# A change to a kernel

A Trainium2 kernel in raw Bass. Each change is traced through the code before it is run; then its result is given, and at the end why.

## The inputs

From the reference program:

~~~python
kernel_name = 'mk_conv_seq_d2_conv_nchw512_25f242'
~~~

The reference program's inputs, by name, type and shape:

~~~text
x: float32 [8, 512, 32, 32]
L0_conv_gamma: float32 [512]
L0_conv_beta: float32 [512]
L0_conv_w_qkv: float32 [1536, 512]
L0_conv_b_qkv: float32 [1536]
L0_conv_w_proj: float32 [512, 512]
L0_conv_b_proj: float32 [512]
L1_conv_gn_gamma: float32 [512]
L1_conv_gn_beta: float32 [512]
L1_conv_q_w: float32 [512, 512]
L1_conv_q_b: float32 [512]
L1_conv_k_w: float32 [512, 512]
L1_conv_k_b: float32 [512]
L1_conv_v_w: float32 [512, 512]
L1_conv_v_b: float32 [512]
L1_conv_proj_w: float32 [512, 512]
L1_conv_proj_b: float32 [512]
~~~

## The kernel

This version passes the check below. Parts that the changes do not touch are left out, as marked.

~~~python
from contextlib import ExitStack
import concourse.bass as bass
from concourse import mybir
ALU = mybir.AluOpType
ACT = mybir.ActivationFunctionType
AX = mybir.AxisListType
F32 = mybir.dt.float32
F32R = mybir.dt.float32r
P = 128
B, C, N = 8, 512, 1024
HEADS, GROUPS = 8, 32
HD = C // HEADS
KT = C // P
MT = N // P
HALF = 512
NH = N // HALF
PAIRS = HEADS // 2
BLK = 2 * MT
GRP = HALF // P
SCALE0 = float(HD) ** -0.5
SCALE1 = float(C) ** -0.5
EPS0, EPS1 = 1e-5, 1e-6
LOWEST = -3.4028234e38
S_PRE = 2 + MT // 2
S_PAIR = BLK + 2 + KT
S_POST = S_PRE + (PAIRS - 1) * S_PAIR + BLK + KT
S_BATCH = S_POST + KT + MT // 2 + MT
T_PAIR = 2 * BLK
T_POST = PAIRS * T_PAIR
T_BATCH = T_POST + 2 + 2 * MT
O_GN1 = 4 * PAIRS
O_GN0 = O_GN1 + 2
O_PV1 = O_GN0 + 2
O_BATCH = O_PV1 + NH * KT
M_BATCH = PAIRS * BLK + MT
R_BATCH = 4 * PAIRS + NH
G_BATCH = 4 * PAIRS
E_PRE, E_PAIR = 4, 6
E_K1 = E_PRE + (PAIRS - 1) * E_PAIR + 2
E_V1 = E_K1 + KT
E_BATCH = E_V1 + MT // 2
GN_STEPS = NH * KT + 4
assert S_BATCH % 2 == 0 and S_PAIR % 2 == 0 and S_POST % 2 == 0 and T_BATCH % 2 == 0 and O_BATCH % 2 == 0
def attention_blocks(nc, x, wq0, wk0, wv0, wp0, wq1, wk1, wv1, wp1, vectors, ident, gmean, out):
    with ExitStack() as ctx:
        def sb(name, shape, dt=F32):
            return ctx.enter_context(nc.sbuf_tensor(name, shape, dt))
        def sem(name):
            return ctx.enter_context(nc.semaphore(name))
        def dram(name, shape):
            return nc.dram_tensor(name, shape, F32, kind="Internal").ap()
        WQK_D = dram("wqk_split", [PAIRS + 1, P, 2 * KT * 2 * P])
        WV_D = dram("wv_split", [P, 2 * KT * C])
        WP_D = dram("wp_split", [PAIRS, P, 2 * C])
        M1_D = dram("m1_split", [P, 2 * KT * C])
        M2_D = dram("m2_split", [P, 2 * KT * C])
        R_D = dram("inverse_sums", [2, GRP, P])
        base = (nc.sbuf_base + 31) // 32 * 32
        sb("arena", [P, 5 * KT * N])
        def at(name, shape, k, dt=F32):
            return nc.alloc_sbuf_tensor_at(name, shape, dt, offset=base + 4 * k)
# ... lines 62 to 66 left out
        xn = at("xn", [P, 2, KT, N], 3 * KT * N, F32R)
        w_raw = at("w_raw", [P, 4, KT, C], 3 * KT * N)
        y = sb("y", [P, KT, N])
        kq = sb("kq", [P, 8, N], F32R)
# ... lines 71 to 73 left out
        wqk = sb("wqk", [P, 2, KT, 2 * P], F32R)
        wp = sb("wp", [P, 2, C], F32R)
# ... lines 76 to 97 left out
        sps = [ctx.enter_context(nc.psum_tensor(f"sps{i}", [P, N], F32)) for i in range(2)]
        tps = [ctx.enter_context(nc.psum_tensor(f"tps{i}", [P, HALF], F32)) for i in range(2)]
        ops = [ctx.enter_context(nc.psum_tensor(f"ops{i}", [P, HALF], F32)) for i in range(2)]
        BQ0, BK0, BV0, BP0, G0, BE0, BQ1, BK1, BV1, BP1, G1, BE1 = range(12)
        KB1, TWC, BO0, BO1 = range(4)
        ptv = pt[:].rearrange("p (l m n) -> p l m n", l=2, m=MT)
        wbig = [pt[:, i * 2 * KT * C:(i + 1) * 2 * KT * C].rearrange("p (l k n) -> p l k n", l=2, k=KT)
                for i in range(2)]
# ... lines 106 to 111 left out
        LOW, HIGH = slice(0, HD), slice(HD, P)
        own = (LOW, HIGH)
        other = (HIGH, LOW)
        s_ready = [sem("s_ready0"), sem("s_ready1")]
        s_free = [sem("s_free0"), sem("s_free1")]
# ... lines 117 to 119 left out
        o_ready = [sem("o_ready0"), sem("o_ready1")]
        o_done = sem("o_done")
# ... lines 122 to 132 left out
        ev_hi = sem("ev_hi")
        first_head = sem("first_head")
        k_dup = sem("k_dup")
# ... lines 136 to 142 left out
        gn_lo = sem("gn_lo")
# ... lines 144 to 146 left out
        wp_in = sem("wp_in")
# ... lines 148 to 159 left out
        p_one = sem("p_one")
        def s_unit(b, u):
            return u % 2, b * (S_BATCH // 2) + u // 2
        def s_pair(b, p, j):
            return j % 2, b * (S_BATCH // 2) + p * (S_PAIR // 2) + (S_PRE + j) // 2
        def o_unit(b, u):
            return u % 2, b * (O_BATCH // 2) + 1 + u // 2
        def o_count(b, u):
            return b * O_BATCH + 2 + u + 1 + 2
        block = ctx.enter_context(nc.Block())
        def halves(t):
            return [t[:, :, h * C:(h + 1) * C] for h in range(2)]
        def split_place(t):
            return t.rearrange("p (l k n) -> p l k n", l=2, k=KT)
# ... lines 174 to 182 left out
        QK_OUT, W_OUT = 2 * 16 * (PAIRS + 1), 16 * (PAIRS + 2)
        @block.sync
        def _(sp):
            def load(dst, w, n):
                sp.dma_start(dst, w.rearrange("(k p) n -> p k n", p=P)).then_inc(w_in[n], 16)
# ... lines 188 to 208 left out
            def store_whole(n, dst, sem):
                sp.dma_start(dst, split[n].bitcast(F32).rearrange("p l k n -> p (l k n)")).then_inc(sem, 16)
# ... lines 211 to 224 left out
            def spread_inverse(c, slot):
                sp.wait_ge(rb_free, c + 1)
                sp.wait_ge(inv_done, c + 1)
                sp.dma_start(R_D[slot].rearrange("g p -> p g"), rinv[:, slot, :],
                             allow_slow_non_contiguous=True).then_inc(r_mid, 16)
                sp.wait_ge(r_mid, 16 * (c + 1))
                src = R_D[slot].rearrange("g p -> (g p)").rearrange("(a n) -> a n", a=1)
                sp.dma_start(rb[:, slot, :], src.broadcast_to([P, HALF])).then_inc(r_in, 16)
            def after_qk(k_unit, q_unit, weights):
                sp.wait_ge(s_free[k_unit[0]], k_unit[1] + 2)
                for t in range(2, 6):
                    a, z = own[t % 2], other[t % 2]
                    sp.dma_start(kq[z, t, :].bitcast(F32), kq[a, t, :].bitcast(F32)).then_inc(k_dup, 16)
                sp.wait_ge(s_ready[q_unit[0]], q_unit[1] + 1)
                sp.dma_start(wqkf, weights).then_inc(wqk_in, 16)
            with sp.Fori(0, B) as b:
# ... lines 241 to 244 left out
                with sp.Fori(0, PAIRS - 1) as p:
                    for g in range(4):
                        spread_inverse(b * R_BATCH + p * 4 + g, g % 2)
                    after_qk(s_pair(b, p, BLK), s_pair(b, p, BLK + 3), WQK_D[p + 2])
                    proj = s_pair(b, p, BLK + 1 + KT)
                    sp.wait_ge(s_ready[proj[0]], proj[1] + 1)
                    sp.dma_start(wpf, WP_D[p + 1]).then_inc(wp_in, 16)
                for g in range(4):
                    spread_inverse(b * R_BATCH + 4 * (PAIRS - 1) + g, g % 2)
                pv = o_unit(b, O_GN1 - 2)
                sp.wait_ge(o_ready[pv[0]], pv[1] + 1)
                sp.dma_start(pt[:, 0:2 * KT * C].bitcast(F32), M1_D).then_inc(m_in, 16)
                sp.dma_start(pt[:, 2 * KT * C:].bitcast(F32), M2_D).then_inc(m_in, 16)
                pv = o_unit(b, O_GN1 - 1)
                sp.wait_ge(y_set, b * KT + KT)
                sp.wait_ge(o_ready[pv[0]], pv[1] + 1)
                sp.dma_start(xin[:], x[bass.ds(following, 1)].rearrange("b p k n -> (b p) k n")).then_inc(x_in, 16)
                proj = s_unit(b, S_POST - 1)
                sp.wait_ge(s_ready[proj[0]], proj[1] + 1)
                sp.dma_start(wpf, WP_D[0]).then_inc(wp_in, 16)
                for h in range(NH):
                    spread_inverse(b * R_BATCH + 4 * PAIRS + h, h)
                    for c in range(KT):
                        if h == NH - 1 and c == KT - 1:
                            bank, n = o_unit(b, O_BATCH - 1)
                            sp.wait_ge(o_ready[bank], n + 1)
                            sp.dma_start(wvf, WV_D).then_inc(wv_in, 16)
                        sp.wait_ge(o_done, o_count(b, O_PV1 + h * KT + c))
                        cols = slice(h * HALF, (h + 1) * HALF)
                        sp.dma_start(out[b, :, c, cols], y[:, c, cols]).then_inc(y_out, 16)
# ... lines 275 to 280 left out
        def _(pe):
            mm = nc.tensor.matmul
            def by_vector(dst, w, col):
                for c in range(KT):
                    for k in range(KT):
                        ins = mm(dst[:, c:c + 1], w[:, k, c * P:(c + 1) * P], vec[:, col, k:k + 1],
                                 start=k == 0, stop=k == KT - 1)
                return ins
            def product(left, right):
                for c in range(KT):
                    for k in range(KT):
                        ins = mm(sps[c // 2][:, c % 2 * HALF:(c % 2 + 1) * HALF],
                                 left[:, k, c * P:(c + 1) * P], right[:, k, :], start=k == 0, stop=k == KT - 1)
                    ins.then_inc(p_mm, 1)
            def s_take(unit):
                pe.wait_ge(s_free[unit[0]], unit[1] + 1)
                return sps[unit[0]]
            def split_mm(dst, left, right):
                n = len(left)
                for k in range(n):
                    for i, (a, w) in enumerate(((0, 0), (0, 1), (1, 0))):
                        ins = mm(dst, left[k][a], right[k][w], start=k == 0 and i == 0,
                                 stop=k == n - 1 and i == 2)
                return ins
            def cut(t, lo, hi):
                return [[t[:, l, k, lo:hi] for l in range(2)] for k in range(KT)]
            def gn_matmul(b, which, u, i):
                bank, n = o_unit(b, u + i)
                pe.wait_ge(o_done, o_count(b, u + i) - 2)
                pe.wait_ge(gn_stat, b * (2 * (KT + 1)) + which * (KT + 1) + KT + i)
                src = mv[:, :, 0] if i == 0 else gs[:, 1, :]
                mm(ops[bank][:, 0:KT], gm[:], src, start=True, stop=True).then_inc(o_ready[bank], 1)
            def two_halves(units, left, right, arrival=None):
                dsts = [s_take(unit) for unit in units]
                for k in range(KT):
                    if arrival is not None:
                        pe.wait_ge(gn_lo, arrival + k + 1)
                    for n, (unit, dst) in enumerate(zip(units, dsts)):
                        for h in range(2):
                            for i, (a, w) in enumerate(((0, 0), (0, 1), (1, 0))):
                                last = mm(dst[:, h * HALF:(h + 1) * HALF], left(n, h, k, a), right(h, k, w),
                                          start=k == 0 and i == 0, stop=k == KT - 1 and i == 2)
                        if k == KT - 1:
                            last.then_inc(s_ready[unit[0]], 1)
            def v_units(b, first, w):
                for m in range(0, MT, 2):
                    two_halves([s_unit(b, first + m // 2)], lambda n, h, k, a: xn[:, a, k, (m + h) * P:(m + h + 1) * P],
                               lambda h, k, l: w[:, l, k, :])
            def channel_units(units, w, los, arrival=None):
                two_halves(units, lambda n, h, k, a: w[:, a, k, los[n]:los[n] + P],
                           lambda h, k, l: xn[:, l, k, h * HALF:(h + 1) * HALF], arrival)
            def scores0(unit, i):
                head, m = i // MT, i % MT
                dst = s_take(unit)
                for h in range(NH):
                    for l in range(2):
                        last = mm(dst[:, h * HALF:(h + 1) * HALF], kq[:, head, m * P:(m + 1) * P],
                                  kq[:, 2 + 2 * l + head, h * HALF:(h + 1) * HALF], start=l == 0, stop=l == 1)
                last.then_inc(s_ready[unit[0]], 1)
            def transposes(t, unit, i):
                pe.wait_ge(s_free[unit[0]], unit[1] + 2)
                for h in range(2):
                    pe.wait_ge(t_done, t + h + 1)
                    for j in range(4):
                        last = nc.tensor.transpose(tps[h][:, j * P:(j + 1) * P],
                                                   pr[:, i % 2, (4 * h + j) * P:(4 * h + j + 1) * P], idn[:])
                    last.then_inc(t_ready[h], 1)
            def pv0(b, p, g, tiles, blocks=range(GRP)):
                lo, hi = blocks[0] * P, blocks[-1] * P + P
                if tiles[0] == 0:
                    if g % 2 == 0:
                        pe.wait_ge(vp_done, b * HEADS + p * 2 + (g // 2 + 1))
                    pe.wait_ge(o_done, b * O_BATCH + p * 4 + (2 + g + 1))
                    pe.wait_ge(t_done, b * T_BATCH + p * T_PAIR + (2 * (GRP * g + blocks[-1] + 1) + 2))
                head = g // 2
                for m in tiles:
                    for l in range(2):
                        last = mm(ops[g % 2][:, lo:hi], vp[:, m, head * P:(head + 1) * P],
                                  pts[g % 2][l][:, m, lo:hi],
                                  start=m == 0 and l == 0, stop=m == MT - 1 and l == 1)
                if tiles[-1] == MT - 1 and blocks[-1] == GRP - 1:
                    last.then_inc(o_ready[g % 2], 1)
            def projection(b, p, h, units):
                pe.wait_ge(o_split, b * G_BATCH + p * 4 + (h + 3 + 1))
                for j, unit in enumerate(units):
                    dst = s_take(unit)
                    for c in range(2):
                        t = 2 * j + c
                        last = split_mm(dst[:, c * HALF:(c + 1) * HALF],
                                        [[wp[:, l, t * P:(t + 1) * P] for l in range(2)]],
                                        [[kq[:, 6 + l, h * HALF:(h + 1) * HALF] for l in range(2)]])
                    last.then_inc(s_ready[unit[0]], 1)
            def pair(b, p, unit_of, more):
                pe.wait_ge(k_dup, b * (64 * PAIRS) + p * 64 + 64)
                scores0(unit_of(0), 0)
                scores0(unit_of(1), 1)
                for i in range(BLK):
                    if i + 2 < BLK:
                        scores0(unit_of(i + 2), i + 2)
                    transposes(b * T_BATCH + p * T_PAIR + 2 * i, unit_of(i), i)
                    if i >= GRP:
                        shares = (0, 3, 6, 8, 8) if i >= BLK - GRP else (0, 2, 4, 6, 8)
                        if shares[i % GRP] < shares[i % GRP + 1]:
                            pv0(b, p, i // GRP - 1, range(shares[i % GRP], shares[i % GRP + 1]))
                if more:
                    pe.wait_ge(wqk_in, b * (16 * PAIRS) + p * 16 + 48)
                    channel_units([unit_of(BLK)], wqk, (P,))
                    pe.wait_ge(wp_in, b * (16 * PAIRS) + p * 16 + 16)
                    projection(b, p, 0, (unit_of(BLK + 1), unit_of(BLK + 2)))
                    pv0(b, p, 3, range(MT))
                    channel_units([unit_of(BLK + 3)], wqk, (0,))
                    projection(b, p, 1, (unit_of(BLK + 4), unit_of(BLK + 5)))
                else:
                    pv0(b, p, 3, range(MT), range(GRP // 2))
                    pv0(b, p, 3, range(MT), range(GRP // 2, GRP))
                    pe.wait_ge(wp_in, b * (16 * PAIRS) + p * 16 + 16)
                    projection(b, p, 0, (unit_of(BLK), unit_of(BLK + 1)))
                    projection(b, p, 1, (unit_of(BLK + 2), unit_of(BLK + 3)))
            pe.wait_ge(w_in[M1], 32)
            product(wk1_raw, wq1_raw)
            pe.wait_ge(c_in, 16 * 3)
# ... lines 402 to 417 left out
            with pe.Fori(0, B) as b:
                pe.wait_ge(p_vec, 7 + 2 * KT)
                pe.wait_ge(wqk_in, b * (16 * PAIRS) + 32)
                channel_units([s_unit(b, 0), s_unit(b, 1)], wqk, (P, 0), b * (2 * KT))
                pe.wait_ge(wv_in, b * 16 + 16)
                v_units(b, 2, wbig[0])
                with pe.Fori(0, PAIRS - 1) as p:
                    pair(b, p, lambda j: s_pair(b, p, j), True)
                pair(b, PAIRS - 1, lambda j: s_unit(b, S_PRE + (PAIRS - 1) * S_PAIR + j), False)
                gn_matmul(b, 1, O_GN1, 0)
                gn_matmul(b, 1, O_GN1, 1)
                pe.wait_ge(m_in, b * 32 + 32)
                for c in range(0, KT, 2):
                    channel_units([s_unit(b, S_POST + c), s_unit(b, S_POST + c + 1)], wbig[0],
                                  (c * P, c * P + P), b * (2 * KT) + KT if c == 0 else None)
                for h in range(NH):
                    pe.wait_ge(t_done, b * T_BATCH + (T_POST + h + 1))
                    split_mm(tps[h][:], cut(tw, 0, P), cut(xn, h * HALF, (h + 1) * HALF)).then_inc(t_ready[h], 1)
                v_units(b, S_POST + KT, wbig[1])
                def scores1(i):
                    unit = s_unit(b, S_POST + KT + MT // 2 + i)
                    dst = s_take(unit)
                    for h in range(NH):
                        last = split_mm(dst[:, h * HALF:(h + 1) * HALF], cut(xn, i * P, (i + 1) * P),
                                        [[kq[:, l * KT + k, h * HALF:(h + 1) * HALF] for l in range(2)]
                                         for k in range(KT)])
                    last.then_inc(s_ready[unit[0]], 1)
# ... lines 445 to 474 left out
        def _(act):
            def hi_of(dst, src, bias, sem, scale=1.0):
                nc.scalar.activation(dst, src, ACT.Identity, bias=bias, scale=scale).then_inc(sem, 1)
            def group_norm(b, src, which):
                act.wait_ge(gn_coef, b * 2 + (which + 1))
                for k in range(KT):
                    hi_of(xn[:, 0, k, :], src[:, k, :], gs[:, 3, k:k + 1], gn_hi, gs[:, 6, k:k + 1])
            def filled(unit):
                act.wait_ge(s_ready[unit[0]], unit[1] + 1)
                return sps[unit[0]]
            def exp(i, m, unit, free):
                act.wait_ge(maxed, m + 1)
                if free is not None:
                    act.wait_ge(t_ready[1], free)
                nc.scalar.activation(pr[:, i % 2, :], sps[unit[0]][:], ACT.Exp, bias=nmax[:, i % 4:i % 4 + 1],
                                     accum_out=rsum[:, i // GRP % 2, i % GRP:i % GRP + 1]).then_inc(s_free[unit[0]], 1)
            def p_hi(t, i, buf):
                for h in range(2):
                    act.wait_ge(t_ready[h], t + 1)
                    dst = pts[buf][0][:, 4 * h:4 * h + 4, i % GRP * P:(i % GRP + 1) * P]
                    nc.scalar.activation(dst, tps[h][:].rearrange("p (m n) -> p m n", m=4),
                                         ACT.Identity, bias=0.0).then_inc(hi_done, 1)
            def move(b, p, g):
                e = g // 2
                act.wait_ge(o_ready[g % 2], b * (O_BATCH // 2) + p * 2 + (1 + g // 2 + 1))
                act.wait_ge(o_done, b * O_BATCH + p * 4 + (2 + g + 2))
                nc.scalar.activation(otmp[own[e], :], ops[g % 2][other[e], :], ACT.Identity,
                                     bias=0.0).then_inc(o_moved, 1)
            def v_hi(p, e):
                src = v32x[:, :, p, e] if isinstance(p, int) else v32[:, :, bass.ds(p * 2 * HD + e * HD, HD)]
                nc.scalar.activation(vpx[:, :, 3 * e, :], src, ACT.Identity, bias=0.0).then_inc(ev_hi, 1)
            def qk_hi(unit, slot, col, p):
                src = filled(unit)
                for e in range(2):
                    bias = vec[own[e], col, p:p + 1] if isinstance(p, int) else vec[own[e], col, bass.ds(p, 1)]
                    hi_of(kq[own[e], slot + e, :], src[own[e], :], bias, ev_hi)
            def pair(b, p, unit_of, more):
                tn = b * (T_BATCH // 2) + p * BLK
                m = b * M_BATCH + p * BLK
                exp(0, m, unit_of(0), None)
                exp(1, m + 1, unit_of(1), None)
                for i in range(BLK):
                    g = i // GRP
                    if i % GRP == 0:
                        act.wait_ge(o_ready[g % 2], b * (O_BATCH // 2) + p * 2 + (1 + g // 2))
                    if i == GRP:
                        act.wait_ge(y_set, b * KT + KT)
                    if i == BLK - 1:
                        move(b, p, 2)
                    p_hi(tn + i, i, g % 2)
                    if i + 2 < BLK:
                        exp(i + 2, m + i + 2, unit_of(i + 2), tn + i + 1)
                    if i >= 2 * GRP and i % GRP == 0:
                        move(b, p, g - 2)
                    if i in (0, GRP):
                        v_hi(p, i // GRP)
                if more:
                    qk_hi(unit_of(BLK), 2, BK0, p + 1)
                move(b, p, 3)
                act.wait_ge(rb_free, b * R_BATCH + p * 4 + (3 + 3))
                cols = slice(HALF, 2 * HALF)
                nc.scalar.activation(kq[own[1], 6, cols], osum[own[1], :], ACT.Identity, bias=0.0).then_inc(o3_hi, 1)
                if more:
                    qk_hi(unit_of(BLK + 3), 0, BQ0, p + 1)
            def merged_hi(n, done, k):
                act.wait_ge(p_mm, done + k + 1)
                nc.scalar.activation(split[n][:, 0, k, :], sps[k // 2][:, k % 2 * HALF:(k % 2 + 1) * HALF],
                                     ACT.Identity, bias=0.0, scale=scales.get(n, 1.0)).then_inc(w_hi[n], 1)
            for k in range(KT):
                if k == 0:
                    act.wait_ge(c_in, 16 * 3)
                merged_hi(M1, 0, k)
            act.wait_ge(x_in, 16)
# ... lines 548 to 596 left out
        def _(dve):
# ... lines 598 to 606 left out
            def lo_part(n, k, src, sem, by=1):
                dve.wait_ge(w_hi[n], k + 1)
                op.scalar_tensor_tensor(out=split[n][:, 1, k, :], in0=src, scalar=scales.get(n, 1.0),
                                        in1=split[n][:, 0, k, :].bitcast(F32), op0=ALU.mult,
                                        op1=ALU.subtract).then_inc(sem, by)
            def split_weight(n):
                dve.wait_ge(w_in[n], 16)
                for k in range(KT):
                    op.tensor_scalar(split[n][:, 0, k, :], raw[n][:, k, :], scales.get(n, 1.0), None,
                                     ALU.mult).then_inc(w_hi[n], 1)
                    if n == WV0:
                        lo_part(n, k, raw[n][:, k, :], wv_in, 16 // KT)
                    else:
                        lo_part(n, k, raw[n][:, k, :], w_lo[n])
            def split_merged(n, ks):
                for k in ks:
                    lo_part(n, k, sps[k // 2][:, k % 2 * HALF:(k % 2 + 1) * HALF],
                            s_free[k // 2] if n == M2 and k % 2 == 1 else w_lo[n])
# ... lines 625 to 637 left out
            def filled(unit):
                dve.wait_ge(s_ready[unit[0]], unit[1] + 1)
                return sps[unit[0]]
            def gn_stats(src, k, h):
                op.bn_stats(bst[:, k, h, :], src[:, k, h * HALF:(h + 1) * HALF]).then_inc(gn_step, 1)
            def gn_mean(b, which):
                dve.wait_ge(gn_step, b * (2 * GN_STEPS) + (which * GN_STEPS + NH * KT))
                op.memset(spare[:, 6:7], 0.0)
                for k in range(KT):
                    op.bn_aggr(mv[:, k, :], bst[:, k, :, :].rearrange("p h s -> p (h s)")).then_inc(gn_stat, 1)
# ... lines 648 to 658 left out
            def gn_variance(b, u, eps):
                bank, n = o_unit(b, u + 1)
                dve.wait_ge(o_ready[bank], n + 1)
                op.tensor_scalar(gs[:, 5, :], ops[bank][:, 0:KT], eps, None, ALU.add).then_inc(o_done, 1)
            def gn_coefficients(b, which, u, gamma, beta):
                step0 = b * (2 * GN_STEPS) + (which * GN_STEPS + NH * KT)
                dve.wait_ge(gn_pow, b * 2 + (which + 1))
                op.tensor_tensor(gs[:, 6, :], gs[:, 7, :], vec[:, gamma, :], ALU.mult).then_inc(gn_step, 1)
                dve.wait_ge(o_done, o_count(b, u))
                dve.wait_ge(gn_step, step0 + 3)
                op.tensor_tensor(gs[:, 4, :], gs[:, 2, :], gs[:, 6, :], ALU.mult).then_inc(gn_step, 1)
                dve.wait_ge(gn_step, step0 + 4)
                op.tensor_tensor(gs[:, 3, :], vec[:, beta, :], gs[:, 4, :], ALU.subtract).then_inc(gn_coef, 1)
                dve.wait_ge(gn_coef, b * 2 + (which + 1))
            def gn_apply(b, which, src, k):
                done = b * (2 * KT) + (which * KT + k)
                if k >= 2:
                    dve.wait_ge(gn_lo, done - 1)
                op.tensor_scalar(pr[:, k % 2, :], src[:, k, :], gs[:, 6, k:k + 1], gs[:, 3, k:k + 1],
                                 ALU.mult, ALU.add).then_inc(gn_val, 1)
                dve.wait_ge(gn_val, done + 1)
                dve.wait_ge(gn_hi, done + 1)
                op.tensor_tensor(xn[:, 1, k, :], pr[:, k % 2, :], xn[:, 0, k, :].bitcast(F32),
                                 ALU.subtract).then_inc(gn_lo, 1)
            def lo_of(dst, src, bias, hi, sem):
                op.scalar_tensor_tensor(out=dst, in0=src, scalar=bias, in1=hi.bitcast(F32), op0=ALU.add,
                                        op1=ALU.subtract).then_inc(sem, 1)
            def vec_of(col, e, p):
                return vec[own[e], col, p:p + 1] if isinstance(p, int) else vec[own[e], col, bass.ds(p, 1)]
            def k_lo(unit, e0, p):
                src = filled(unit)
                for e in range(2):
                    dve.wait_ge(ev_hi, e0 + e + 1)
                    lo_of(kq[own[e], 4 + e, :], src[own[e], :], vec_of(BK0, e, p), kq[own[e], 2 + e, :],
                          s_free[unit[0]] if e else first_head)
            def q_lo(unit, e0, p):
                src = filled(unit)
                for e in range(2):
                    dve.wait_ge(ev_hi, e0 + e + 1)
                    lo_of(kq[other[e], e, :], src[own[e], :], vec_of(BQ0, e, p), kq[own[e], e, :],
                          s_free[unit[0]] if e else first_head)
            def v_lo(e0, p, e):
                src = v32x[:, :, p, e] if isinstance(p, int) else v32[:, :, bass.ds(p * 2 * HD + e * HD, HD)]
                dve.wait_ge(ev_hi, e0 + 1)
                op.tensor_tensor(vpx[:, :, 1 + e, :], src, vpx[:, :, 3 * e, :].bitcast(F32),
                                 ALU.subtract).then_inc(vp_done, 1)
            def row_max(unit, m, i):
                src = filled(unit)
                op.tensor_reduce(out=nmax[:, i % 4:i % 4 + 1], in_=src[:], axis=AX.X, op=ALU.max,
                                 negate=True).then_inc(maxed, 1)
            def p_lo_part(m, i, buf):
                for h in range(2):
                    dve.wait_ge(hi_done, m * 2 + h + 1)
                    cols = slice(i % GRP * P, (i % GRP + 1) * P)
                    hi, lo = (t[:, 4 * h:4 * h + 4, cols] for t in pts[buf])
                    op.tensor_tensor(lo, tps[h][:].rearrange("p (m n) -> p m n", m=4), hi.bitcast(F32),
                                     ALU.subtract).then_inc(t_done, 1)
            def inverse(unit, i, sent=None):
                if sent is not None:
                    dve.wait_ge(r_mid, sent)
                dve.wait_ge(s_free[unit[0]], unit[1] + 2)
                slot = i // GRP % 2
                op.reciprocal(rinv[:, slot, :], rsum[:, slot, :]).then_inc(inv_done, 1)
            def joined(b, p, g):
                e = g // 2
                c = b * G_BATCH + p * 4 + g
                dve.wait_ge(o_moved, c + 1)
                dve.wait_ge(o_split, c + 1)
                op.tensor_tensor(osum[own[e], :], ops[g % 2][own[e], :], otmp[own[e], :], ALU.add).then_inc(o_done, 1)
            def add_projection(h, j, unit):
                cols = slice(h * HALF, (h + 1) * HALF)
                src = filled(unit)
                two = y[:, 2 * j:2 * j + 2, cols]
                op.tensor_tensor(two, src[:].rearrange("p (c n) -> p c n", c=2), two, ALU.add).then_inc(s_free[unit[0]], 1)
            def added_stats(h, j, unit):
                dve.wait_ge(s_free[unit[0]], unit[1] + 2)
                for c in range(2):
                    gn_stats(y, 2 * j + c, h)
            def pair(b, p, unit_of, more):
                m = b * M_BATCH + p * BLK
                row_max(unit_of(0), m, 0)
                row_max(unit_of(1), m + 1, 1)
                for i in range(BLK):
                    if i + 2 < BLK:
                        row_max(unit_of(i + 2), m + i + 2, i + 2)
                    if i > 2 * GRP and i % GRP == 1:
                        joined(b, p, i // GRP - 2)
                    if i == BLK - 1:
                        joined(b, p, 2)
                    if i in (1, GRP + 1):
                        v_lo(b * E_BATCH + p * E_PAIR + (E_PRE + i // GRP), p, i // GRP)
                    if i % GRP == GRP - 1:
                        g = i // GRP
                        inverse(unit_of(i), i, b * (16 * R_BATCH) + p * 64 + 16 * (g - 1) if g >= 2 else None)
                    p_lo_part(m + i, i, i // GRP % 2)
                dve.wait_ge(y_set, b * KT + KT)
                e0 = b * E_BATCH + p * E_PAIR + (E_PRE + 2)
                if more:
                    k_lo(unit_of(BLK), e0, p + 1)
                    add_projection(0, 0, unit_of(BLK + 1))
                    add_projection(0, 1, unit_of(BLK + 2))
                joined(b, p, 3)
                w, cols = own[1], slice(HALF, 2 * HALF)
                dve.wait_ge(o_done, b * O_BATCH + p * 4 + (2 + 3 + 3))
                dve.wait_ge(r_in, b * (16 * R_BATCH) + p * 64 + 64)
                op.tensor_tensor(osum[w, :], osum[w, :], rb[w, 1, :], ALU.mult).then_inc(rb_free, 1)
                if not more:
                    add_projection(0, 0, unit_of(BLK))
                dve.wait_ge(rb_free, b * R_BATCH + p * 4 + (3 + 3))
                dve.wait_ge(o3_hi, b * PAIRS + p + 1)
                op.tensor_tensor(kq[w, 7, cols], osum[w, :], kq[w, 6, cols].bitcast(F32), ALU.subtract).then_inc(o_split, 1)
                if more:
                    q_lo(unit_of(BLK + 3), e0 + 2, p + 1)
                    add_projection(1, 0, unit_of(BLK + 4))
                    add_projection(1, 1, unit_of(BLK + 5))
                else:
                    add_projection(0, 1, unit_of(BLK + 1))
                    added_stats(0, 0, unit_of(BLK))
                    add_projection(1, 0, unit_of(BLK + 2))
                    add_projection(1, 1, unit_of(BLK + 3))
                    added_stats(0, 1, unit_of(BLK + 1))
                    added_stats(1, 0, unit_of(BLK + 2))
                    added_stats(1, 1, unit_of(BLK + 3))
            dve.wait_ge(x_in, 16)
            for k in range(KT):
                for h in range(NH):
# ... lines 785 to 805 left out
            dve.wait_ge(p_mm, 2 * KT + 3)
            op.tensor_tensor(der[:, BO1, :], tps[0][:, 0:KT], vec[:, BP1, :], ALU.add).then_inc(p_vec, 1)
            with dve.Fori(0, B) as b:
                k_lo(s_unit(b, 0), b * E_BATCH, 0)
                q_lo(s_unit(b, 1), b * E_BATCH + 2, 0)
                with dve.Fori(0, PAIRS - 1) as p:
                    pair(b, p, lambda j: s_pair(b, p, j), True)
                pair(b, PAIRS - 1, lambda j: s_unit(b, S_PRE + (PAIRS - 1) * S_PAIR + j), False)
                gn_mean(b, 1)
# ... lines 815 to 835 left out
                def row_max1(i):
                    unit = s_unit(b, S_POST + KT + MT // 2 + i)
                    src = filled(unit)
                    op.memset(spare[:, 7:8], 0.0)
                    op.tensor_tensor_reduce(out=src[:], in0=src[:], in1=trow[:], scale=1.0, scalar=LOWEST,
                                            op0=ALU.add, op1=ALU.max,
                                            accum_out=rmax[:, i % 4:i % 4 + 1]).then_inc(raw_max, 1)
                    dve.wait_ge(raw_max, b * MT + i + 1)
                    op.tensor_scalar(nmax[:, i % 4:i % 4 + 1], rmax[:, i % 4:i % 4 + 1], -1.0, None,
                                     ALU.mult).then_inc(maxed, 1)
# ... lines 846 to 892 left out
        def _(pool):
            op = nc.gpsimd
            def group_norm(b, u):
                pool.wait_ge(o_done, o_count(b, u + 1))
                op.tensor_tensor(gs[:, 7, :], gs[:, 5, :], expo[:], ALU.pow).then_inc(gn_pow, 1)
            def pair(b, p):
                for g in range(3):
                    c = b * (3 * PAIRS) + p * 3 + g
                    w = own[g // 2]
                    cols = slice(g % 2 * HALF, (g % 2 + 1) * HALF)
                    pool.wait_ge(o_done, b * O_BATCH + p * 4 + (2 + g + 3))
                    pool.wait_ge(r_in, b * (16 * R_BATCH) + p * 64 + 16 * (g + 1))
                    op.tensor_tensor(kq[w, 6, cols], osum[w, :], rb[w, g % 2, :], ALU.mult).then_inc(o_hi, 1)
                    pool.wait_ge(o_hi, c + 1)
                    op.tensor_tensor(osum[w, :], osum[w, :], rb[w, g % 2, :], ALU.mult).then_inc(rb_free, 1)
                    pool.wait_ge(rb_free, b * R_BATCH + p * 4 + (g + 3))
                    op.tensor_tensor(kq[w, 7, cols], osum[w, :], kq[w, 6, cols].bitcast(F32),
                                     ALU.subtract).then_inc(o_split, 1)
            pool.wait_ge(p_one, 2)
            for n, s in enumerate((o_split, rb_free, rb_free)):
                op.memset(pspare[:, n:n + 1], 0.0).then_inc(s, 1)
# ... lines 914 to 920 left out
def kernel(**inputs):
# ... lines 922 to 925 left out
    def arr(name):
        return _np.asarray(inputs[name])
    def column(a):
        return _np.ascontiguousarray(a.reshape(-1, P).T)
# ... lines 930 to 942 left out
    for name, a in given.items():
        a = _np.ascontiguousarray(a)
        arrays[f"in_{name}"] = a
        args[name] = nc.dram_tensor(f"in_{name}", a.shape, _mybir.dt.from_np(a.dtype), kind="ExternalInput").ap()
    args["out"] = nc.dram_tensor("out_x", (B, P, KT, N), _mybir.dt.float32, kind="ExternalOutput").ap()
# ... lines 948 to 952 left out
~~~

## The check

Each version is built for the chip and then run in the instruction-level simulator with its race detector on. The run must end, and the outputs must be finite and agree with the reference within bounds. A version can fail by a data race, a semaphore race, a deadlock, NaN or inf, wrong values, a read of memory that it has not written, or a refusal by the build. The simulator fills memory that was never written with NaN and refuses most reads of bytes that still belong to an earlier tile.

## Change 1, to the kernel above

~~~diff
--- before.py
+++ after.py
@@ -22,13 +22,14 @@
 EPS0, EPS1 = 1e-5, 1e-6
 LOWEST = -3.4028234e38
 S_PRE = 2 + MT // 2
-S_PAIR = BLK + 2 + KT
-S_POST = S_PRE + (PAIRS - 1) * S_PAIR + BLK + KT
+S_PAIR = BLK + 2
+S_POST = S_PRE + (PAIRS - 1) * S_PAIR + BLK
 S_BATCH = S_POST + KT + MT // 2 + MT
 T_PAIR = 2 * BLK
 T_POST = PAIRS * T_PAIR
 T_BATCH = T_POST + 2 + 2 * MT
-O_GN1 = 4 * PAIRS
+O_PAIR = 4 + NH * KT
+O_GN1 = O_PAIR * PAIRS
 O_GN0 = O_GN1 + 2
 O_PV1 = O_GN0 + 2
 O_BATCH = O_PV1 + NH * KT
@@ -164,6 +165,10 @@
             return j % 2, b * (S_BATCH // 2) + p * (S_PAIR // 2) + (S_PRE + j) // 2
         def o_unit(b, u):
             return u % 2, b * (O_BATCH // 2) + 1 + u // 2
+        def o_pair(b, p, u):
+            return u % 2, b * (O_BATCH // 2) + p * (O_PAIR // 2) + (1 + u // 2)
+        def o_pair_count(b, p, u):
+            return b * O_BATCH + p * O_PAIR + (2 + u + 1 + 2)
         def o_count(b, u):
             return b * O_BATCH + 2 + u + 1 + 2
         block = ctx.enter_context(nc.Block())
@@ -245,22 +250,22 @@
                 with sp.Fori(0, PAIRS - 1) as p:
                     for g in range(4):
                         spread_inverse(b * R_BATCH + p * 4 + g, g % 2)
-                    after_qk(s_pair(b, p, BLK), s_pair(b, p, BLK + 3), WQK_D[p + 2])
-                    proj = s_pair(b, p, BLK + 1 + KT)
-                    sp.wait_ge(s_ready[proj[0]], proj[1] + 1)
+                    after_qk(s_pair(b, p, BLK), s_pair(b, p, BLK + 1), WQK_D[p + 2])
+                    proj = o_pair(b, p, O_PAIR - 1)
+                    sp.wait_ge(o_ready[proj[0]], proj[1] + 1)
                     sp.dma_start(wpf, WP_D[p + 1]).then_inc(wp_in, 16)
                 for g in range(4):
                     spread_inverse(b * R_BATCH + 4 * (PAIRS - 1) + g, g % 2)
-                pv = o_unit(b, O_GN1 - 2)
+                pv = o_unit(b, (PAIRS - 1) * O_PAIR + 2)
                 sp.wait_ge(o_ready[pv[0]], pv[1] + 1)
                 sp.dma_start(pt[:, 0:2 * KT * C].bitcast(F32), M1_D).then_inc(m_in, 16)
                 sp.dma_start(pt[:, 2 * KT * C:].bitcast(F32), M2_D).then_inc(m_in, 16)
-                pv = o_unit(b, O_GN1 - 1)
+                pv = o_unit(b, (PAIRS - 1) * O_PAIR + 3)
                 sp.wait_ge(y_set, b * KT + KT)
                 sp.wait_ge(o_ready[pv[0]], pv[1] + 1)
                 sp.dma_start(xin[:], x[bass.ds(following, 1)].rearrange("b p k n -> (b p) k n")).then_inc(x_in, 16)
-                proj = s_unit(b, S_POST - 1)
-                sp.wait_ge(s_ready[proj[0]], proj[1] + 1)
+                proj = o_unit(b, O_GN1 - 1)
+                sp.wait_ge(o_ready[proj[0]], proj[1] + 1)
                 sp.dma_start(wpf, WP_D[0]).then_inc(wp_in, 16)
                 for h in range(NH):
                     spread_inverse(b * R_BATCH + 4 * PAIRS + h, h)
@@ -310,25 +315,27 @@
                 pe.wait_ge(gn_stat, b * (2 * (KT + 1)) + which * (KT + 1) + KT + i)
                 src = mv[:, :, 0] if i == 0 else gs[:, 1, :]
                 mm(ops[bank][:, 0:KT], gm[:], src, start=True, stop=True).then_inc(o_ready[bank], 1)
-            def two_halves(units, left, right, arrival=None):
+            def two_halves(units, left, right, order):
                 dsts = [s_take(unit) for unit in units]
-                for k in range(KT):
+                for n, k, arrival in order:
                     if arrival is not None:
-                        pe.wait_ge(gn_lo, arrival + k + 1)
-                    for n, (unit, dst) in enumerate(zip(units, dsts)):
-                        for h in range(2):
-                            for i, (a, w) in enumerate(((0, 0), (0, 1), (1, 0))):
-                                last = mm(dst[:, h * HALF:(h + 1) * HALF], left(n, h, k, a), right(h, k, w),
-                                          start=k == 0 and i == 0, stop=k == KT - 1 and i == 2)
-                        if k == KT - 1:
-                            last.then_inc(s_ready[unit[0]], 1)
+                        pe.wait_ge(gn_lo, arrival)
+                    for h in range(2):
+                        for i, (a, w) in enumerate(((0, 0), (0, 1), (1, 0))):
+                            last = mm(dsts[n][:, h * HALF:(h + 1) * HALF], left(n, h, k, a), right(h, k, w),
+                                      start=k == 0 and i == 0, stop=k == KT - 1 and i == 2)
+                    if k == KT - 1:
+                        last.then_inc(s_ready[units[n][0]], 1)
             def v_units(b, first, w):
                 for m in range(0, MT, 2):
                     two_halves([s_unit(b, first + m // 2)], lambda n, h, k, a: xn[:, a, k, (m + h) * P:(m + h + 1) * P],
-                               lambda h, k, l: w[:, l, k, :])
-            def channel_units(units, w, los, arrival=None):
+                               lambda h, k, l: w[:, l, k, :], [(0, k, None) for k in range(KT)])
+            def channel_units(units, w, los, order):
                 two_halves(units, lambda n, h, k, a: w[:, a, k, los[n]:los[n] + P],
-                           lambda h, k, l: xn[:, l, k, h * HALF:(h + 1) * HALF], arrival)
+                           lambda h, k, l: xn[:, l, k, h * HALF:(h + 1) * HALF], order)
+            def channel_unit(unit, w, lo, arrival=None):
+                channel_units([unit], w, (lo,), [(0, k, None if arrival is None else arrival + k + 1)
+                                                 for k in range(KT)])
             def scores0(unit, i):
                 head, m = i // MT, i % MT
                 dst = s_take(unit)
@@ -350,7 +357,7 @@
                 if tiles[0] == 0:
                     if g % 2 == 0:
                         pe.wait_ge(vp_done, b * HEADS + p * 2 + (g // 2 + 1))
-                    pe.wait_ge(o_done, b * O_BATCH + p * 4 + (2 + g + 1))
+                    pe.wait_ge(o_done, b * O_BATCH + p * O_PAIR + (2 + g + 1))
                     pe.wait_ge(t_done, b * T_BATCH + p * T_PAIR + (2 * (GRP * g + blocks[-1] + 1) + 2))
                 head = g // 2
                 for m in tiles:
@@ -360,20 +367,14 @@
                                   start=m == 0 and l == 0, stop=m == MT - 1 and l == 1)
                 if tiles[-1] == MT - 1 and blocks[-1] == GRP - 1:
                     last.then_inc(o_ready[g % 2], 1)
-            def projection(b, p, h, units):
+            def projection(b, p, h):
                 pe.wait_ge(o_split, b * G_BATCH + p * 4 + (h + 3 + 1))
-                for j, unit in enumerate(units):
-                    dst = s_take(unit)
-                    for c in range(2):
-                        t = 2 * j + c
-                        last = split_mm(dst[:, c * HALF:(c + 1) * HALF],
-                                        [[wp[:, l, t * P:(t + 1) * P] for l in range(2)]],
-                                        [[kq[:, 6 + l, h * HALF:(h + 1) * HALF] for l in range(2)]])
-                    last.then_inc(s_ready[unit[0]], 1)
+                for c in range(KT):
+                    u = 4 + h * KT + c
+                    pe.wait_ge(o_done, o_pair_count(b, p, u) - 2)
+                    split_mm(ops[u % 2][:], [[wp[:, l, c * P:(c + 1) * P] for l in range(2)]],
+                             [[kq[:, 6 + l, h * HALF:(h + 1) * HALF] for l in range(2)]]).then_inc(o_ready[u % 2], 1)
             def pair(b, p, unit_of, more):
-                pe.wait_ge(k_dup, b * (64 * PAIRS) + p * 64 + 64)
-                scores0(unit_of(0), 0)
-                scores0(unit_of(1), 1)
                 for i in range(BLK):
                     if i + 2 < BLK:
                         scores0(unit_of(i + 2), i + 2)
@@ -384,18 +385,20 @@
                             pv0(b, p, i // GRP - 1, range(shares[i % GRP], shares[i % GRP + 1]))
                 if more:
                     pe.wait_ge(wqk_in, b * (16 * PAIRS) + p * 16 + 48)
-                    channel_units([unit_of(BLK)], wqk, (P,))
-                    pe.wait_ge(wp_in, b * (16 * PAIRS) + p * 16 + 16)
-                    projection(b, p, 0, (unit_of(BLK + 1), unit_of(BLK + 2)))
+                    channel_unit(unit_of(BLK), wqk, P)
+                    channel_unit(unit_of(BLK + 1), wqk, 0)
                     pv0(b, p, 3, range(MT))
-                    channel_units([unit_of(BLK + 3)], wqk, (0,))
-                    projection(b, p, 1, (unit_of(BLK + 4), unit_of(BLK + 5)))
+                    pe.wait_ge(k_dup, b * (64 * PAIRS) + p * 64 + 128)
+                    q_unit = unit_of(BLK + 1)
+                    pe.wait_ge(s_free[q_unit[0]], q_unit[1] + 2)
+                    scores0(unit_of(BLK + 2), 0)
+                    scores0(unit_of(BLK + 3), 1)
                 else:
                     pv0(b, p, 3, range(MT), range(GRP // 2))
                     pv0(b, p, 3, range(MT), range(GRP // 2, GRP))
-                    pe.wait_ge(wp_in, b * (16 * PAIRS) + p * 16 + 16)
-                    projection(b, p, 0, (unit_of(BLK), unit_of(BLK + 1)))
-                    projection(b, p, 1, (unit_of(BLK + 2), unit_of(BLK + 3)))
+                pe.wait_ge(wp_in, b * (16 * PAIRS) + p * 16 + 16)
+                projection(b, p, 0)
+                projection(b, p, 1)
             pe.wait_ge(w_in[M1], 32)
             product(wk1_raw, wq1_raw)
             pe.wait_ge(c_in, 16 * 3)
@@ -418,18 +421,25 @@
             with pe.Fori(0, B) as b:
                 pe.wait_ge(p_vec, 7 + 2 * KT)
                 pe.wait_ge(wqk_in, b * (16 * PAIRS) + 32)
-                channel_units([s_unit(b, 0), s_unit(b, 1)], wqk, (P, 0), b * (2 * KT))
+                channel_unit(s_unit(b, 0), wqk, P, b * (2 * KT))
+                channel_unit(s_unit(b, 1), wqk, 0)
                 pe.wait_ge(wv_in, b * 16 + 16)
                 v_units(b, 2, wbig[0])
+                pe.wait_ge(k_dup, b * (64 * PAIRS) + 64)
+                scores0(s_unit(b, S_PRE), 0)
+                scores0(s_unit(b, S_PRE + 1), 1)
                 with pe.Fori(0, PAIRS - 1) as p:
                     pair(b, p, lambda j: s_pair(b, p, j), True)
                 pair(b, PAIRS - 1, lambda j: s_unit(b, S_PRE + (PAIRS - 1) * S_PAIR + j), False)
                 gn_matmul(b, 1, O_GN1, 0)
                 gn_matmul(b, 1, O_GN1, 1)
                 pe.wait_ge(m_in, b * 32 + 32)
-                for c in range(0, KT, 2):
-                    channel_units([s_unit(b, S_POST + c), s_unit(b, S_POST + c + 1)], wbig[0],
-                                  (c * P, c * P + P), b * (2 * KT) + KT if c == 0 else None)
+                arrival = b * (2 * KT) + KT
+                channel_units([s_unit(b, S_POST), s_unit(b, S_POST + 1)], wbig[0], (0, P),
+                              [(0, 0, arrival + 1), (1, 0, None), (0, 1, arrival + 2), (1, 1, None),
+                               (0, 2, arrival + 3), (0, 3, arrival + 4), (1, 2, None), (1, 3, None)])
+                for c in range(2, KT):
+                    channel_unit(s_unit(b, S_POST + c), wbig[0], c * P)
                 for h in range(NH):
                     pe.wait_ge(t_done, b * T_BATCH + (T_POST + h + 1))
                     split_mm(tps[h][:], cut(tw, 0, P), cut(xn, h * HALF, (h + 1) * HALF)).then_inc(t_ready[h], 1)
@@ -496,8 +506,8 @@
                                          ACT.Identity, bias=0.0).then_inc(hi_done, 1)
             def move(b, p, g):
                 e = g // 2
-                act.wait_ge(o_ready[g % 2], b * (O_BATCH // 2) + p * 2 + (1 + g // 2 + 1))
-                act.wait_ge(o_done, b * O_BATCH + p * 4 + (2 + g + 2))
+                act.wait_ge(o_ready[g % 2], b * (O_BATCH // 2) + p * (O_PAIR // 2) + (1 + g // 2 + 1))
+                act.wait_ge(o_done, b * O_BATCH + p * O_PAIR + (2 + g + 2))
                 nc.scalar.activation(otmp[own[e], :], ops[g % 2][other[e], :], ACT.Identity,
                                      bias=0.0).then_inc(o_moved, 1)
             def v_hi(p, e):
@@ -516,7 +526,7 @@
                 for i in range(BLK):
                     g = i // GRP
                     if i % GRP == 0:
-                        act.wait_ge(o_ready[g % 2], b * (O_BATCH // 2) + p * 2 + (1 + g // 2))
+                        act.wait_ge(o_ready[g % 2], b * (O_BATCH // 2) + p * (O_PAIR // 2) + (1 + g // 2))
                     if i == GRP:
                         act.wait_ge(y_set, b * KT + KT)
                     if i == BLK - 1:
@@ -530,12 +540,11 @@
                         v_hi(p, i // GRP)
                 if more:
                     qk_hi(unit_of(BLK), 2, BK0, p + 1)
+                    qk_hi(unit_of(BLK + 1), 0, BQ0, p + 1)
                 move(b, p, 3)
                 act.wait_ge(rb_free, b * R_BATCH + p * 4 + (3 + 3))
                 cols = slice(HALF, 2 * HALF)
                 nc.scalar.activation(kq[own[1], 6, cols], osum[own[1], :], ACT.Identity, bias=0.0).then_inc(o3_hi, 1)
-                if more:
-                    qk_hi(unit_of(BLK + 3), 0, BQ0, p + 1)
             def merged_hi(n, done, k):
                 act.wait_ge(p_mm, done + k + 1)
                 nc.scalar.activation(split[n][:, 0, k, :], sps[k // 2][:, k % 2 * HALF:(k % 2 + 1) * HALF],
@@ -725,19 +734,16 @@
                 dve.wait_ge(o_moved, c + 1)
                 dve.wait_ge(o_split, c + 1)
                 op.tensor_tensor(osum[own[e], :], ops[g % 2][own[e], :], otmp[own[e], :], ALU.add).then_inc(o_done, 1)
-            def add_projection(h, j, unit):
-                cols = slice(h * HALF, (h + 1) * HALF)
-                src = filled(unit)
-                two = y[:, 2 * j:2 * j + 2, cols]
-                op.tensor_tensor(two, src[:].rearrange("p (c n) -> p c n", c=2), two, ALU.add).then_inc(s_free[unit[0]], 1)
-            def added_stats(h, j, unit):
-                dve.wait_ge(s_free[unit[0]], unit[1] + 2)
-                for c in range(2):
-                    gn_stats(y, 2 * j + c, h)
+            def add_projection(b, p, h, c):
+                bank, n = o_pair(b, p, 4 + h * KT + c)
+                there = y[:, c, h * HALF:(h + 1) * HALF]
+                dve.wait_ge(o_ready[bank], n + 1)
+                op.tensor_tensor(there, ops[bank][:], there, ALU.add).then_inc(o_done, 1)
+            def added_stats(b, p, h, c):
+                dve.wait_ge(o_done, o_pair_count(b, p, 4 + h * KT + c))
+                gn_stats(y, c, h)
             def pair(b, p, unit_of, more):
                 m = b * M_BATCH + p * BLK
-                row_max(unit_of(0), m, 0)
-                row_max(unit_of(1), m + 1, 1)
                 for i in range(BLK):
                     if i + 2 < BLK:
                         row_max(unit_of(i + 2), m + i + 2, i + 2)
@@ -755,30 +761,33 @@
                 e0 = b * E_BATCH + p * E_PAIR + (E_PRE + 2)
                 if more:
                     k_lo(unit_of(BLK), e0, p + 1)
-                    add_projection(0, 0, unit_of(BLK + 1))
-                    add_projection(0, 1, unit_of(BLK + 2))
+                    q_lo(unit_of(BLK + 1), e0 + 2, p + 1)
                 joined(b, p, 3)
                 w, cols = own[1], slice(HALF, 2 * HALF)
-                dve.wait_ge(o_done, b * O_BATCH + p * 4 + (2 + 3 + 3))
+                dve.wait_ge(o_done, b * O_BATCH + p * O_PAIR + (2 + 3 + 3))
                 dve.wait_ge(r_in, b * (16 * R_BATCH) + p * 64 + 64)
                 op.tensor_tensor(osum[w, :], osum[w, :], rb[w, 1, :], ALU.mult).then_inc(rb_free, 1)
-                if not more:
-                    add_projection(0, 0, unit_of(BLK))
+                if more:
+                    row_max(unit_of(BLK + 2), m + BLK, 0)
+                else:
+                    add_projection(b, p, 0, 0)
                 dve.wait_ge(rb_free, b * R_BATCH + p * 4 + (3 + 3))
                 dve.wait_ge(o3_hi, b * PAIRS + p + 1)
                 op.tensor_tensor(kq[w, 7, cols], osum[w, :], kq[w, 6, cols].bitcast(F32), ALU.subtract).then_inc(o_split, 1)
                 if more:
-                    q_lo(unit_of(BLK + 3), e0 + 2, p + 1)
-                    add_projection(1, 0, unit_of(BLK + 4))
-                    add_projection(1, 1, unit_of(BLK + 5))
-                else:
-                    add_projection(0, 1, unit_of(BLK + 1))
-                    added_stats(0, 0, unit_of(BLK))
-                    add_projection(1, 0, unit_of(BLK + 2))
-                    add_projection(1, 1, unit_of(BLK + 3))
-                    added_stats(0, 1, unit_of(BLK + 1))
-                    added_stats(1, 0, unit_of(BLK + 2))
-                    added_stats(1, 1, unit_of(BLK + 3))
+                    add_projection(b, p, 0, 0)
+                for c in range(1, KT):
+                    add_projection(b, p, 0, c)
+                    if more and c == 1:
+                        row_max(unit_of(BLK + 3), m + BLK + 1, 1)
+                for c in range(KT):
+                    add_projection(b, p, 1, c)
+                    if not more and c > 0:
+                        added_stats(b, p, 0, c - 1)
+                if not more:
+                    added_stats(b, p, 0, KT - 1)
+                    for c in range(KT):
+                        added_stats(b, p, 1, c)
             dve.wait_ge(x_in, 16)
             for k in range(KT):
                 for h in range(NH):
@@ -808,6 +817,8 @@
             with dve.Fori(0, B) as b:
                 k_lo(s_unit(b, 0), b * E_BATCH, 0)
                 q_lo(s_unit(b, 1), b * E_BATCH + 2, 0)
+                row_max(s_unit(b, S_PRE), b * M_BATCH, 0)
+                row_max(s_unit(b, S_PRE + 1), b * M_BATCH + 1, 1)
                 with dve.Fori(0, PAIRS - 1) as p:
                     pair(b, p, lambda j: s_pair(b, p, j), True)
                 pair(b, PAIRS - 1, lambda j: s_unit(b, S_PRE + (PAIRS - 1) * S_PAIR + j), False)
@@ -900,7 +911,7 @@
                     c = b * (3 * PAIRS) + p * 3 + g
                     w = own[g // 2]
                     cols = slice(g % 2 * HALF, (g % 2 + 1) * HALF)
-                    pool.wait_ge(o_done, b * O_BATCH + p * 4 + (2 + g + 3))
+                    pool.wait_ge(o_done, b * O_BATCH + p * O_PAIR + (2 + g + 3))
                     pool.wait_ge(r_in, b * (16 * R_BATCH) + p * 64 + 16 * (g + 1))
                     op.tensor_tensor(kq[w, 6, cols], osum[w, :], rb[w, g % 2, :], ALU.mult).then_inc(o_hi, 1)
                     pool.wait_ge(o_hi, c + 1)
~~~

### Trace

1. The hunks, in order.
- Constants: S_PAIR = 18, S_POST = 6+54+16 = 76, S_BATCH = 92, O_PAIR = 12, O_GN1 = 48, O_GN0 = 50, O_PV1 = 52, O_BATCH = 60. All asserted sums are even.
- New helpers `o_pair` and `o_pair_count`.
- sync: the q unit becomes BLK+1. `wpf` reload and x/M loads wait on `o_ready` with new unit numbers.
- PE `two_halves`: takes an explicit order; `channel_unit` added.
- PE `pv0`: the `o_done` stride becomes O_PAIR.
- PE `projection`: writes `ops[u % 2]` instead of `sps`.
- PE `pair`: the first two score units move to the end of the previous pair, and before the loop for p=0.
- ACT: strides; Q's `qk_hi` before `move(3)`.
- DVE: `add_projection` per c from `ops`, stats per c, `row_max` of the first two units moved likewise.
- Pool: the `o_done` stride.

2. `sps` numbering. Does unit 18 of pair p equal unit 0 of pair p+1? `s_pair` gives bank 0, index 46b+9p+12; the next pair's j=0 gives 46b+9(p+1)+3, the same. For the last pair, j=0..15 covers units 60..75 and S_POST = 76 follows without a gap. `s_take(76)` asks `s_free[0]` for the release of unit 74, which is `exp(14)`. The chain is whole.

3. `ops` numbering. `o_count` says unit u leaves `o_done` at u+5. `pv0` asks 12p+g+3, the release of unit g-2 of that pair. For pair 1, g=0, this is 15, which is unit 10 of pair 0, a projection on bank 0. `projection` asks `o_pair_count(b, p, u) - 2`: u=4 wants 12p+7 (`joined(2)`), u=5 wants 12p+8 (`joined(3)`), u=11 wants 12p+14 (the add of u=9). DVE increments in the order joined 0..3, then h=0 c=0..3, then h=1 c=0..3, so each threshold names the right unit. `o_ready[bank]` after unit u stands at 30b+6p+2+u//2, and `add_projection` waits for n+1, that value. `gn_matmul` at unit 48 waits for unit 46's release. Numbers agree.

4. PSUM sharing. Can PE overwrite `ops[0]` at u=4 while ACT still reads it in `move(2)`? `joined(2)` waits `o_moved` before it increments `o_done`, and PE waits on that increment, so both readers are finished. Output [128, 512] fp32 is one 2 KiB bank, with start on the first of three matmuls. `add_projection` takes one PSUM and one SBUF tensor, within the Trainium skill's limit of one PSUM input for VectorE.

5. Q and K for the early scores. `scores0(unit_of(BLK + 2), 0)` reads K halves in slots 2..5 and Q in slots 0 and 1. K: the k_dup wait is 256b+64p+128. The duplicates for pair 0 are the first 64 and pair p+1's bring the total to 64p+128, so every one has landed. The DMAs themselves waited on `s_free` of the K unit, from `k_lo` e=1, itself behind `ev_hi`. Q: `pe.wait_ge(s_free[q_unit[0]], q_unit[1] + 2)` is the release by `q_lo` e=1, which waited on both `ev_hi` counts of ACT. Does `q_lo` with e0+2 match ACT's new order? ACT does two v, two K, two Q; e0 = 6b-batch base + E_PRE+2, so K takes e0+1, e0+2 and Q e0+3, e0+4. It matches.

6. For p=0 of a batch, the extra `s_free` wait is absent. `v_units` took unit 3, which waits for unit 1's release, the Q unit. PE has passed that before `scores0(s_unit(b, S_PRE), 0)`, and `k_dup` ≥ 256b+64 stands ahead.

7. Are old K/Q overwritten too soon? ACT writes them after `s_ready` of units BLK and BLK+1. PE issued the sixteenth `scores0` before these, and the Trainium skill states matmuls complete in program order. The same argument covers `wqk`: SP reloads after `s_ready` of the Q unit, now the later of the two readers.

8. Cyclic waits at a pair's end, p=0. PE: K (needs exp 14's release), Q (exp 15's), `pv0(3)` (`joined(1)`, t_done), k_dup, scores 18 and 19, projections. SP: spread g=3 needs rb_free 4 (two initial, pool g=0 and 1) and `inverse` at i=15, then the duplicates after `k_lo`. DVE: `k_lo`, `q_lo`, `joined(3)` (needs `move(3)` and pool's g=2 split), r_in 64, multiply, `row_max(18)`. That row_max needs scores 18, which need k_dup and Q release, both earlier in DVE's order. Then rb_free 6, o3_hi, the split, adds. ACT's `move(3)` needs `pv0(3)`, which precedes k_dup, scores 18 and 19 and the projections on PE. Then u=6 needs the add of u=4, which follows DVE's split; that split needs rb_free 6 and ACT's o3_hi. No edge returns.

9. Next pair on ACT: `exp(0)`, `exp(1)`, then `o_ready[0]` ≥ 30b+6(p+1)+1, meaning all six even units of pair p. Their adds precede DVE's next loop and need nothing more of ACT; `row_max(19)` after add (0,1) needs scores 19, issued before the projections. It drains. The wait is also stronger than needed for `pts[0]` and `vp`, since u=10 comes after `pv0(3)` on PE.

10. Last pair: `add_projection(b, p, 0, 0)` precedes DVE's split. u=4 needs o_split 4p+4, met by pool's third split plus the initial one, so PE can produce it. h=1 waits 4p+5, DVE's split. No cycle.

11. Reused small buffers. `row_max(18)` writes `nmax` slot 0, last read by `exp(12)`; DVE passed `inverse` at i=15, which waited `exp(15)`'s release. `exp(0)` overwrites `pr[:, 0]`, read by transposes(14); maxed follows scores 18, after that transpose on PE. `rsum` slot 0 was read by `inverse` at i=11 before the row_max. All held.

12. `kq` 6/7 in pair p+1: pool waits on `joined(0)`, which DVE issues after the adds that waited every projection. `wp` reload: `o_pair(b, p, 11)`, the last projection. Covered.

13. `y`: adds of pair p+1 follow the wait o_done ≥ 12(p+1)+8, above every earlier add. `added_stats` waits its own u; even for (0, c-1) eight increments of gn_step result, as `gn_mean` expects NH*KT.

14. sync tail: `(PAIRS - 1) * O_PAIR + 2` = 38 is pv g=2, +3 is pv g=3, the same events as the old 14 and 15; 47 is the last projection.

15. `two_halves` orders. In the S_POST list each n runs k=0..3 once; start and stop fall correctly; arrivals rise 1..4 and (1, k) comes after a wait for k. Unit 1 of a batch, without waits, follows unit 0, which waited all four. `channel_unit` for c=2 takes after unit 76's release; consumers run in that order as far as printed.

16. bias_terms, gn_deviation, kernel, pv1 and residual are partly left out; nothing printed contradicts the new counts there.

17. Weighing: no fault was found. The riskiest access is the early `scores0` on next-pair Q and K, closed by `q_unit[1] + 2` and the `+ 128` on k_dup. The forecast is a pass, with residual doubt about unseen consumers.

Verdict before the run: it passes the check (chance of passing: 87 in 100).

### Result

The version passed the check.

## Why change 1 passed

A near version failed with a data race:

~~~text
RaceCondition: Single-core race (core 0)
READ(kq) without proper synchronization with prior op WRITE(kq) which is Activation instruction #80, but this READ is only synchronized with Activation instructions through #79.
Prior Instruction I-2984 : ACT Activation out=[dt.float32r@kq_set:[[8192, 64], [1, 1024]]] in=[dt.float32@sps1_set:[[1024, 64], [1, 1024]], dt.float32@vec_set:R[Activation_tmp_2982][[48, 64], [1, 1]], 1, 0] func=ActivationFunctionType.Identity  update:S[ev_hi]++1
[cut]
~~~

From that version to this one:

~~~diff
--- before.py
+++ after.py
@@ -390,4 +390,6 @@
                     pv0(b, p, 3, range(MT))
                     pe.wait_ge(k_dup, b * (64 * PAIRS) + p * 64 + 128)
+                    q_unit = unit_of(BLK + 1)
+                    pe.wait_ge(s_free[q_unit[0]], q_unit[1] + 2)
                     scores0(unit_of(BLK + 2), 0)
                     scores0(unit_of(BLK + 3), 1)
~~~

The riskiest place is the end of `pair`, where `scores0(unit_of(BLK + 2), 0)` now reads the next pair's Q. That call takes bank 0, so its `s_take` waits only for the release of K's unit BLK. Q's unit BLK+1 lies on bank 1. The `k_dup` wait covers K alone: its DMAs copy slots 2 to 5.

The near version lacked `pe.wait_ge(s_free[q_unit[0]], q_unit[1] + 2)`. Its message shows an ACT `Identity` from `sps1` into `kq` with a `vec` bias, updating `ev_hi`, which is `qk_hi` on Q's unit. The read is ordered through Activation #79, likely K's second write, while #80 is likely Q's e=0 write to slot 0; the reader is likely that first `scores0`, which the message does not print.

With the line present, PE waits for the release `q_lo` gives at e=1. `q_lo` has waited for both `ev_hi` counts by then, so the ACT parts and the DVE parts are ordered before the read.

In the kernel before the change, `projection(b, p, 1, ...)` took unit BLK+5, whose `s_take` waited for the release of Q's unit BLK+3. Moving projection to `ops` removed that. The rule, that a read on one engine of what another engine wrote must be ordered after that write, here by a wait on a release given after it, comes from the code and the message.

On a chip. No chip run of this version is shown, and a pass in the simulator leaves that open.

The trace in hindsight. The forecast was right. Step 5 decided it, naming `s_free` of the Q unit as the order for slots 0 and 1, and step 6 showed why the first pair of a batch needs no extra line: unit 3's take already waits for unit 1. Step 5 has two false details. Score units 0 and 1 both belong to head 0, so the early `scores0` calls read Q in slot 0 and K in slots 2 and 4 only, not slots 0 and 1 and slots 2..5; the waits it names cover these all the same. The other is "6b-batch base"; E_BATCH is 24 + 4 + 4 = 32, so e0 is 32b + 6p + 6. The counts e0+1 to e0+4 still match. The recounted thresholds of steps 2, 3, 8 and 14 hold. The pass settles, in the simulator, the doubts of step 16 on left-out consumers, and the cycles examined in steps 8 to 10.

To carry over. When score matmuls are moved ahead of work whose bank take also ordered their operands, list each operand's writers and check that a wait on PE covers each; here `k_dup` covered K but not Q.
